# A change to a kernel

A Trainium2 kernel in raw Bass. Each change is traced through the code before it is run; then its result is given, and at the end why.

## The inputs

From the reference program:

~~~python
kernel_name = 'mk_flamingo_gated_d4_seqx_r8_2fc57e'
~~~

The reference program's inputs, by name, type and shape:

~~~text
x: float32 [4, 512, 128]
ctx_1024: float32 [4, 154, 128]
fside_Bx16xSxS2_0: float32 [4, 16, 512, 154]
mask_1x1xSxS2_ik0: int32 [1, 1, 512, 154]
g_xattn: float32 [4]
g_ffn: float32 [4]
L0_xattn_Wq: float32 [128, 128]
L0_xattn_Wk: float32 [128, 128]
L0_xattn_Wv: float32 [128, 128]
L0_xattn_Wo: float32 [128, 128]
L0_xattn_W1: float32 [512, 128]
L0_xattn_b1: float32 [512]
L0_xattn_W2: float32 [128, 512]
L0_xattn_b2: float32 [128]
L0_xattn_g1: float32 [128]
L0_xattn_be1: float32 [128]
L0_xattn_g2: float32 [128]
L0_xattn_be2: float32 [128]
L0_ffn_Wr: float32 [128, 8]
L0_ffn_W1: float32 [8, 128, 512]
L0_ffn_W3: float32 [8, 128, 512]
L0_ffn_W2: float32 [8, 512, 128]
L1_xattn_W_Q: float32 [128, 1024]
L1_xattn_W_K: float32 [128, 1024]
L1_xattn_W_V: float32 [128, 1024]
L1_xattn_W_O: float32 [1024, 128]
L1_ffn_router_w: float32 [16, 128]
L1_ffn_router_bias: float32 [16]
L1_ffn_up_proj: float32 [16, 128, 64]
L1_ffn_gate_proj: float32 [16, 128, 64]
L1_ffn_down_proj: float32 [16, 64, 128]
L1_ffn_sh_gate: float32 [128, 128]
L1_ffn_sh_up: float32 [128, 128]
L1_ffn_sh_down: float32 [128, 128]
L2_xattn_Wq: float32 [128, 128]
L2_xattn_bq: float32 [128]
L2_xattn_Wk: float32 [128, 128]
L2_xattn_bk: float32 [128]
L2_xattn_Wv: float32 [128, 128]
L2_xattn_bv: float32 [128]
L2_xattn_Wo: float32 [128, 128]
L2_xattn_bo: float32 [128]
L2_ffn_Wr: float32 [8, 128]
L2_ffn_W1: float32 [8, 128, 512]
L2_ffn_W2: float32 [8, 512, 128]
L3_xattn_Wk: float32 [128, 128]
L3_xattn_Wv: float32 [128, 128]
L3_xattn_bv: float32 [128]
L3_xattn_Wq: float32 [128, 128]
L3_xattn_bq: float32 [128]
L3_xattn_Wo: float32 [128, 128]
L3_xattn_bo: float32 [128]
L3_ffn_ln1_w: float32 [128]
L3_ffn_ln1_b: float32 [128]
L3_ffn_q_w: float32 [128, 128]
L3_ffn_q_b: float32 [128]
L3_ffn_k_w: float32 [128, 128]
L3_ffn_k_b: float32 [128]
L3_ffn_v_w: float32 [128, 128]
L3_ffn_v_b: float32 [128]
L3_ffn_o_w: float32 [128, 128]
L3_ffn_o_b: float32 [128]
L3_ffn_ln2_w: float32 [128]
L3_ffn_ln2_b: float32 [128]
L3_ffn_router_w: float32 [128, 16]
L3_ffn_fc1_w: float32 [16, 128, 512]
L3_ffn_fc1_b: float32 [16, 512]
L3_ffn_fc2_w: float32 [16, 512, 128]
L3_ffn_fc2_b: float32 [16, 128]
~~~

## The kernel

This version passes the check below. Parts that the changes do not touch are left out, as marked.

~~~python
from contextlib import ExitStack, contextmanager
import numpy as np
import concourse.bass as bass
from concourse import mybir
ALU = mybir.AluOpType
ACT = mybir.ActivationFunctionType
F32 = mybir.dt.float32
I32 = mybir.dt.int32
AX_X = mybir.AxisListType.X
P = 128
B, S, D = 4, 512, 128
NT = B * S // P
TB = S // P
S2 = 154
KM_, KR = 128, S2 - 128
H = 16
# ... lines 17 to 21 left out
LOW = -3.0e38
MASKED = -1.0e30
NOWHERE = 1.0e6
UL2 = 6
PAY = D + 2
# ... lines 27 to 58 left out
    at, cols = 0, []
# ... lines 60 to 67 left out
COLS = ["L0_xattn_g1", "L0_xattn_be1", "L2_xattn_bq", "L2_xattn_bk", "L3_xattn_bq", "L3_ffn_q_b", "L3_ffn_k_b",
# ... lines 69 to 79 left out
    def __init__(self, eng, sem, base=0):
        self.eng, self.sem, self.base, self.i, self.per, self.k = eng, sem, base, 0, 0, 0
    def done(self, ins):
        ins.then_inc(self.sem, 1)
        self.k += 1
    def wait(self):
        self.eng.wait_ge(self.sem, self.i * self.per + (self.base + self.k))
# ... lines 87 to 94 left out
        self.cleared, self.sent, self.back, self.got = 0, 0, [0, 0], 0
@contextmanager
def stage(nc, m, name):
    m.now_sems = []
    def sem(s):
        m.now_sems.append(nc.alloc_semaphore(f"{name}_{s}"))
        return m.now_sems[-1]
    yield sem
    for s in m.last_sems:
        nc.release_semaphore(s)
    m.last_sems = m.now_sems
def clear_last(m, sp):
    for s in m.last_sems:
        sp.sem_clear(s)
def ln_stats_vector(nc, dve, own, stats, tmp, src, var_ready, std_ready, std_count=1):
# ... lines 110 to 139 left out
def attention(nc, m, c):
    nm, dv, tiles, mode = c["name"], c["dv"], c["tiles"], c["mode"]
    W = dv + 1
    n = len(tiles)
    NTL = B * n
    KB = H * dv // P
    OB = 1 if dv == 8 else HG
    OH = H // OB
# ... lines 148 to 150 left out
    NZ = TB if mode == "bias" else 2
    NKM = B if mode == "causal" else 2
    VC = min(512, H * dv)
    COL = dv == 8
    with ExitStack() as ctx:
        sb = lambda s, shape: ctx.enter_context(nc.sbuf_tensor(f"{nm}_{s}", shape, F32))
        ps = lambda s, shape: ctx.enter_context(nc.psum_tensor(f"{nm}_{s}", shape, F32))
        sem = ctx.enter_context(stage(nc, m, nm))
        stats, ln = sb("stats", [P, NT, 6]), sb("ln", [P, 9, NT])
        xn, xnT = sb("xn", [P, 2, D]), sb("xnT", [P, 2, P])
        G = sb("G", [P, B, H, S2])
        Z = sb("Z", [P, NZ, H, S2])
        if mode == "bias":
            room = m.pair[:].rearrange("p a t d -> p (a t d)")[:, 0:H * S2].rearrange("p (h k) -> p h k", k=S2)
            keys_of = [sb("KM", [P, H, S2])[:], room]
        else:
            KM = Z if mode == "mask" else sb("KM", [P, NKM, H, S2])
            keys_of = [KM[:, j] for j in range(NKM)]
        Zr = sb("Zr", [P, 2, HG, RR])
        mask = sb("mask", [P, TB, S2]) if mode == "mask" else None
        mx = sb("mx", [P, 2, H])
        E, Er = sb("E", [P, 2, H, P]), sb("Er", [RR, 2, HG, P])
        KT = E[:].rearrange("p a h q -> p (a h q)")[:, 0:2 * KB * S2].rearrange("p (a j k) -> p a j k", a=2, k=S2)
        V, Vr = sb("V", [P, B, H, W]), sb("Vr", [RR, B, HG, HG * W])
        On, rin, OT = sb("On", [P, H, dv]), sb("rin", [P, H, 1]), sb("OT", [P, KB, P])
# ... lines 176 to 181 left out
        psS, psT, psO = ps("psS", [P, 2, 512]), ps("psT", [P, 2, 512]), ps("psO", [P, 2, 512])
        psM, psY = ps("psM", [P, 512]), ps("psY", [P, 512])
        own_v = sem("own_v")
        var_ready, std_ready = sem("var_ready"), sem("std_ready")
        loaded, bias_in = sem("loaded"), [sem(f"bias_in{i}") for i in range(TB if mode == "bias" else 0)]
        ctr_ready, kv_full, kv_free = sem("ctr_ready"), sem("kv_full"), sem("kv_free")
        r_full, r_free, g_full, g_free, km_ready = sem("r_full"), sem("r_free"), sem("g_full"), sem("g_free"), sem("km_ready")
        xn_ready, x_full, x_done = sem("xn_ready"), sem("x_full"), sem("x_done")
# ... lines 190 to 195 left out
        s_full, s_free, t_full, t_free = sem("s_full"), sem("s_free"), sem("t_full"), sem("t_free")
        o_full, o_free, m_full, m_free = sem("o_full"), sem("o_free"), sem("m_full"), sem("m_free")
        y_full, y_free, z_ready = sem("y_full"), sem("y_free"), sem("z_ready")
        yr_full, yr_free = (sem("yr_full"), sem("yr_free")) if mode == "causal" else (None, None)
        block = ctx.enter_context(nc.Block())
        kv_bank = [psS[:, 0], psS[:, 1], psO[:, 0], psO[:, 1]]
        r_bank = [psM[:], psY[:]]
# ... lines 203 to 213 left out
        def _(sp):
            clear_last(m, sp)
            if mode == "mask":
                sp.dma_start(maski[:], m.mask.rearrange("(i p) k -> p i k", p=P)).then_inc(loaded, 16)
            if mode == "bias":
                for i in range(TB):
                    sp.dma_start(Z[:, i], m.bias[0, :, i * P:(i + 1) * P].rearrange("h p k -> p h k")).then_inc(bias_in[i], 16)
                with sp.Fori(0, B - 1) as b:
                    for i in range(TB):
                        sp.wait_ge(t_full, At(b, i, TB).n(NTT, NTT * (NZ + 1)))
                        sp.dma_start(Z[:, i], m.bias[bass.ds(b + 1, 1), :, i * P:(i + 1) * P].rearrange(
                            "o h p k -> p (o h) k")).then_inc(bias_in[i], 16)
# ... lines 226 to 332 left out
        def _(pe):
# ... lines 334 to 398 left out
            def scores(t, g):
                w = min(GH, H - GH * g)
                hs = slice(GH * g, GH * g + w)
                if g == 0:
                    pe.wait_ge(x_done, t.n(1, 1))
                pe.wait_ge(s_free, t.n(NG, g + 1))
                last = pe.matmul(psS[:, g % 2, 0:w * S2], xnT[:, t.par],
                                 G[:, t.among(1), hs].rearrange("p o h k -> p (o h k)"), start=True, stop=mode != "causal")
                if mode == "causal":
                    last = pe.matmul(psS[:, g % 2, 0:w * S2], bqr[:],
                                     KM[:, t.among(1), hs].rearrange("p o h k -> p (o h k)"), start=False, stop=True)
                last.then_inc(s_full, 1)
            def turn_x(t):
                pe.wait_ge(xn_ready, t.n(1, 1))
                pe.wait_ge(m_free, t.n(NV, NV))
                pe.wait_ge(x_done, t.n(1, 0)) if not t.static() or t.r >= 1 else None
                pe.transpose(psM[:, 0:P], xn[:, t.par], m.ident).then_inc(x_full, 1)
# ... lines 416 to 425 left out
            def project(t):
# ... lines 427 to 449 left out
            def values(t, g):
# ... lines 451 to 505 left out
        def _(dve):
# ... lines 507 to 549 left out
            def normalise(t):
                at = t.b * TB + tiles[t.k]
                at = slice(at, at + 1) if t.static() else bass.ds(at, 1)
                src, mean, r = m.X[:, at].rearrange("p o d -> p (o d)"), ln[:, 0, at], ln[:, 1, at]
                if mode == "bias":
                    nc.vector.tensor_scalar(m.XN[:, at].rearrange("p o d -> p (o d)"), src, mean, r, ALU.subtract, ALU.mult)
                dve.wait_ge(x_full, t.n(1, 1))
                nc.vector.tensor_scalar(xn[:, t.par], src, mean, r, ALU.subtract, ALU.mult).then_inc(xn_ready, 1)
            def maxima(t, g):
                w = min(GH, H - GH * g)
                if g == 0:
                    if mode == "bias":
                        dve.wait_ge(bias_in[t.k], t.b * 16 + 16)
                    dve.wait_ge(t_full, t.n(NTT, NTT))
                    dve.wait_ge(z_ready, t.n(2 * HG, 2 * HG))
                dve.wait_ge(s_full, t.n(NG, 2 * NG + g + 1))
                nc.vector.memset(pad[:, t.k * NG + g:t.k * NG + g + 1], 0.0)
                for hh in range(w):
                    h = GH * g + hh
                    add = Z[:, t.k, h] if mode == "bias" else mask[:, t.k] if mode == "mask" else m.causal[tiles[t.k]]
# ... lines 570 to 573 left out
            def residual(t):
                at = t.b * TB + tiles[t.k]
                at = slice(at, at + 1) if t.static() else bass.ds(at, 1)
                x = m.X[:, at, :].rearrange("p o d -> p (o d)")
                dve.wait_ge(y_full, t.n(1, 2))
                if mode == "causal" and t.k == 0:
                    own.done(nc.vector.tensor_copy(ys[:], psY[:, 0:D]))
                    own.wait()
                if mode == "bias":
                    x1 = m.X1[:, at, :].rearrange("p o d -> p (o d)")
                    dve.wait_ge(xn_ready, t.n(1, 1))
                    nc.vector.tensor_tensor(x1, psY[:, 0:D], m.XN[:, at].rearrange("p o d -> p (o d)"), ALU.add
                                            ).then_inc(y_free, 1)
                else:
                    nc.vector.scalar_tensor_tensor(x, psY[:, 0:D], m.gate(c["gate"]), x, ALU.mult, ALU.add
                                                   ).then_inc(y_free, 1)
                if mode == "causal" and t.k == n - 1:
                    dve.wait_ge(yr_full, t.b + 1)
                    for i in range(2):
                        at = t.b * TB + i
                        at = slice(at, at + 1) if t.static() else bass.ds(at, 1)
                        x = m.X[:, at, :].rearrange("p o d -> p (o d)")
                        last = nc.vector.scalar_tensor_tensor(x, psY[:, 0:D], m.gate(c["gate"]), x, ALU.mult, ALU.add)
                    last.then_inc(yr_free, 1)
            def divide(t, o):
# ... lines 599 to 604 left out
                else:
                    dve.wait_ge(o_full, t.n(OB, 2 * OB + o + 1))
                    out = psO[:, bank, 0:OH * W].rearrange("p (h d) -> p h d", d=W)
                hs = slice(o * OH, (o + 1) * OH)
                own.done(nc.vector.reciprocal(rin[:, hs], out[:, :, dv:W]))
                own.wait()
                nc.vector.tensor_tensor(On[:, hs], out[:, :, 0:dv], rin[:, hs].broadcast_to([P, OH, dv]), ALU.mult
                                        ).then_inc(o_free, 1)
            def step(t):
                u, o = t + -2, t + -1
                for g in range(NG):
                    if (t + 1).exists(NTL):
                        maxima(t + 1, g)
                    if COL and g == 1 and u.exists(NTL):
                        divide(u, 0)
                    if not COL and 1 <= g <= OB and o.exists(NTL):
                        divide(o, g - 1)
                    if g == 2 and (t + 2).exists(NTL):
                        normalise(t + 2)
                    if not COL and g == 3 and u.exists(NTL):
                        residual(u)
                if COL and u.exists(NTL):
                    residual(u)
            def around(i):
                if i is not None:
                    own.loop(i, n * OB + (mode == "causal"))
# ... lines 631 to 636 stand in the diff
        ps = lambda s, shape: ctx.enter_context(nc.psum_tensor(f"{name}_{s}", shape, F32))
        sem = ctx.enter_context(stage(nc, m, name))
        stats, ln = sb("stats", [P, NT, 6]), sb("ln", [P, 9, NT])
        psT = ps("psT", [P, NT // TB, 512])
        own_v, var_ready, std_ready = sem("own_v"), sem("var_ready"), sem("std_ready")
        x_ready, t_full, xt_ready = sem("x_ready"), sem("t_full"), sem("xt_ready")
        if router:
            r = Router(nc, sb, ps, sem, m, router)
        block = ctx.enter_context(nc.Block())
        @block.sync
        def _(sp):
            clear_last(m, sp)
            if name == "L0n1":
                sp.wait_ge(m.rest_loaded, 16 * (len(KEPT) - NFIRST))
        @block.scalar
        def _(act):
            act.wait_ge(var_ready, 1)
            nc.scalar.activation(ln[:, 8], ln[:, 7], ACT.Sqrt).then_inc(std_ready, 1)
            for c in range(NT // TB if turn else 0):
                act.wait_ge(t_full, c + 1)
                dst_t = m.XT[:, c * 512:(c + 1) * 512]
                if w is None:
                    nc.scalar.copy(dst_t, psT[:, c]).then_inc(xt_ready, 1)
                else:
                    nc.scalar.activation(dst_t, psT[:, c], ACT.Identity, bias=b, scale=w).then_inc(xt_ready, 1)
            if router:
                r.scalar(act)
        @block.tensor
        def _(pe):
            for t in range(NT if turn else 0):
                pe.wait_ge(x_ready, t + 1)
                last = pe.transpose(psT[:, t // TB, (t % TB) * P:(t % TB + 1) * P], dst[:, t], m.ident)
                if t % TB == TB - 1:
                    last.then_inc(t_full, 1)
            if router:
                r.tensor(pe, xt_ready)
        @block.vector
        def _(dve):
            own = Own(dve, own_v)
            ln_stats_vector(nc, dve, own, stats, ln, src, var_ready, std_ready)
            for t in range(NT):
                nc.vector.tensor_scalar(dst[:, t], src[:, t], ln[:, 0, t:t + 1], ln[:, 1, t:t + 1], ALU.subtract, ALU.mult
                                        ).then_inc(x_ready, 1)
            if router:
                r.vector(dve, own)
class Router:
    def __init__(self, nc, sb, ps, sem, m, c):
        self.nc, self.m, self.c = nc, m, c
        E = c["E"]
# ... lines 686 to 695 left out
    def tensor(self, pe, xt_ready):
        c, m = self.c, self.m
        for t in range(NT):
            pe.wait_ge(xt_ready, t // TB + 1)
            last = pe.matmul(self.psL[:, t], m.XT[:, t * P:(t + 1) * P], c["w"], start=(t == 0), stop=(t == NT - 1),
                             skip_group_check=True)
# ... lines 702 to 713 left out
        last = nc.scalar.activation(v[:, 3], v[:, 2], ACT.Exp)
# ... lines 715 to 790 left out
            step(nc.vector.tensor_scalar(m.slot_share[:], v[:, 6:8], m.gate(c["gate"]), None, ALU.mult))
# ... lines 792 to 811 left out
        step(nc.vector.tensor_tensor(self.be[:, 2], self.be[:, 1], m.const["rows"].broadcast_to([P, NBLOCKS]), ALU.add))
        step(nc.vector.tensor_copy(m.block_rows[:], self.be[:, 2]))
    def positions(self, dve, own, step):
# ... lines 815 to 818 left out
        for k in range(ks):
            sums = self.psC[:, k, 256:256 + n].rearrange("p (t e) -> p t e", e=E)
# ... lines 821 to 834 left out
def experts(nc, m, name, c):
    EB, split, J = c["w1"].shape[0], c.get("split", 1), c["w1"].shape[2] // P
    C = NT // TB
    U = min(4, EB)
    glu = "w3" in c
    acc = c["dst"]
    with ExitStack() as ctx:
        sb = lambda s, shape: ctx.enter_context(nc.sbuf_tensor(f"{name}_{s}", shape, F32))
        ps = lambda s, shape: ctx.enter_context(nc.psum_tensor(f"{name}_{s}", shape, F32))
        sem = ctx.enter_context(stage(nc, m, name))
# ... lines 845 to 850 left out
        psY = ps("psY", [P, 2 * split, 512])
        w_in = [sem(f"w_in{u}") for u in range(U)]
        a_full, a_free, b_full, b_free = sem("a_full"), sem("a_free"), sem("b_full"), sem("b_free")
        y_full, y_free, part = sem("y_full"), sem("y_free"), sem("part")
        block = ctx.enter_context(nc.Block())
# ... lines 856 to 865 left out
        def _(sp):
            clear_last(m, sp)
            for u in range(U):
                load(sp, lambda a: a[u], u)
            if EB > U:
                with sp.Fori(0, EB // U - 1) as i:
                    for u in range(U):
                        sp.wait_ge(y_full, i * (U * C) + ((u + 1) * C + 2))
                        load(sp, lambda a: a[bass.ds(i * U + (U + u), 1)].rearrange(
                            "o p f -> p (o f)" if len(a.shape) == 3 else "o p j f -> p (o j) f"), u)
# ... lines 876 to 942 left out
                def gate(k):
                    for j in range(J):
                        x = n.take()
                        bank = j % 2 if J > 1 else k % 2
                        dve.wait_ge(a_free, x + 3)
                        dve.wait_ge(b_full, x + 1)
                        nc.vector.tensor_tensor(h[:, k % 2, j], h[:, k % 2, j], psB[:, bank], ALU.mult).then_inc(b_free, 1)
# ... lines 950 to 983 left out
    slots, results = m.slots[c["key"]], m.results[c["key"]]
    cleared, sent0, back0 = m.cleared, m.sent, list(m.back)
# ... lines 986 to 988 left out
    m.back = [back0[p] + TOT // 2 * per[p] for p in range(2)]
    with ExitStack() as ctx:
        sb = lambda s, shape: ctx.enter_context(nc.sbuf_tensor(f"{name}_{s}", shape, F32))
        ps = lambda s, shape: ctx.enter_context(nc.psum_tensor(f"{name}_{s}", shape, F32))
        sem = ctx.enter_context(stage(nc, m, name))
# ... lines 994 to 1001 left out
        psT, psA, psY = ps("psT", [P, 2, 512]), ps("psA", [P, 2, 512]), ps("psY", [P, 2, 512])
# ... lines 1003 to 1008 left out
        t_full, t_free = sem("t_full"), sem("t_free")
# ... lines 1010 to 1012 left out
        y_full, y_free, y_ready, summed = sem("y_full"), sem("y_free"), sem("y_ready"), sem("summed")
        block = ctx.enter_context(nc.Block())
# ... lines 1015 to 1138 left out
                def gate(k):
                    w = units[k][2] * P
                    for j in range(J):
                        x = n.take()
                        dve.wait_ge(a_free, x + 3)
                        dve.wait_ge(b_full, x + (2 * J + 1))
                        nc.vector.tensor_tensor(h[:, k % 2, j, 0:w], h[:, k % 2, j, 0:w], psB[:, j % 2, 0:w], ALU.mult
                                                ).then_inc(b_free, 1)
# ... lines 1147 to 1211 left out
def add_layer(nc, m, name, src, gate, w=None, b=None):
    with ExitStack() as ctx:
        own_v = ctx.enter_context(stage(nc, m, name))("own")
        block = ctx.enter_context(nc.Block())
        @block.sync
        def _(sp):
            clear_last(m, sp)
        @block.vector
        def _(dve):
            own = Own(dve, own_v)
            if w is not None:
                own.done(nc.vector.tensor_tensor(src[:], src[:], w.unsqueeze(1).broadcast_to([P, NT, D]), ALU.mult))
                own.wait()
                own.done(nc.vector.tensor_tensor(src[:], src[:], b.unsqueeze(1).broadcast_to([P, NT, D]), ALU.add))
                own.wait()
            nc.vector.scalar_tensor_tensor(m.X[:], src[:], m.gate(gate), m.X[:], ALU.mult, ALU.add)
def single_head(nc, m):
    nm, w = "L3x", m.w
    SC = 1.0 / float(np.sqrt(np.float32(D)))
    BK = B * S2
    with ExitStack() as ctx:
        sb = lambda s, shape: ctx.enter_context(nc.sbuf_tensor(f"{nm}_{s}", shape, F32))
        ps = lambda s, shape: ctx.enter_context(nc.psum_tensor(f"{nm}_{s}", shape, F32))
        sem = ctx.enter_context(stage(nc, m, nm))
        stats, ln = sb("stats", [P, NT, 6]), sb("ln", [P, 9, NT])
        xnT = sb("xnT", [P, 2, 512])
        KT, G, V, Vr = sb("KT", [P, BK]), sb("G", [P, BK]), sb("V", [P, B, D]), sb("Vr", [KR, B, D])
        bqr, nmx, nms = sb("bqr", [P, P]), sb("nmx", [P, 2, TB]), sb("nms", [P, 2, TB])
        rs, rin = sb("rs", [P, 2, TB]), sb("rin", [P, 2, TB])
        pr = sb("pr", [P, 2, TB, S2])
        PT, PTr, OT = sb("PT", [P, 512]), sb("PTr", [KR, 512]), sb("OT", [P, 512])
        psX, psS, psP, psPr = ps("psX", [P, 512]), ps("psS", [P, 2, 512]), ps("psP", [P, 512]), ps("psPr", [P, 512])
        psO, psY, psK = ps("psO", [P, 512]), ps("psY", [P, 512]), ps("psK", [P, 512])
        own_v, var_ready, std_ready = sem("own_v"), sem("var_ready"), sem("std_ready")
        b_ready, k_full, k_done, g_full, g_done, v_full, v_done = (
            sem(s) for s in ("b_ready", "k_full", "k_done", "g_full", "g_done", "v_full", "v_done"))
        xn_ready, x_full, xt_done = sem("xn_ready"), sem("x_full"), sem("xt_done")
        s_full, m_ready, e_ready, p_ready = sem("s_full"), sem("m_ready"), sem("e_ready"), sem("p_ready")
# ... lines 1250 to 1255 left out
        def _(sp):
            clear_last(m, sp)
# ... lines 1258 to 1377 left out
def self_attention(nc, m, d):
# ... lines 1379 to 1385 left out
    max_parts = nc.dram_tensor("max_parts", (B * HG, 3, HG, S), BF).ap()
    with ExitStack() as ctx0:
        VW = H * (DH + 1) + 24
# ... lines 1389 to 1459 left out
            def _(sp):
                clear_last(m, sp)
                sp.wait_ge(lo_ready, C)
                for i in range(3):
                    sp.dma_start(q_parts[i].rearrange("j p t -> p j t"), parts[:, 0, i:i + 1].broadcast_to([P, 3, NT * P])
                                 ).then_inc(stored, 16)
                sp.wait_ge(lo_ready, 2 * C)
                sp.dma_start(k_parts.rearrange("s p t -> p s t"), parts[:, 1]).then_inc(stored, 16)
                sp.wait_ge(stored, 64)
        with ExitStack() as ctx:
# ... lines 1470 to 1480 left out
            E = sb("E", [P, 2, HG, EW])
# ... lines 1482 to 1557 left out
            def _(pool):
                with pool.Fori(0, B) as i:
                    for r in range(4):
                        g = At(i, r)
                        pool.wait_ge(av_full, g.n(1, 1))
                        nc.gpsimd.tensor_copy(VG[:, g.par], V[:, bass.ds(i * TB, TB), r * HG * (DH + 1):r * HG * (DH + 1) + VW4]
                                              ).then_inc(vg_ready, 1)
            @block.tensor
            def _(pe):
# ... lines 1567 to 1573 left out
                def scores(g, h):
                    if h == 0:
                        pe.wait_ge(stack_in[g.slot], g.b * ND + ND)
                    for k, group in enumerate(SG):
                        pe.wait_ge(s_free, g.n(12, 3 * h + k + 1))
                        tiles = place(group, lambda t: (t + 1) * P)
                        for n, (t, at, wd) in enumerate(tiles):
                            pe.matmul(psS[:, k, at:at + wd], QS[0:TR, g.slot, h, t * P:(t + 1) * P], KS[0:TR, g.slot, h, 0:wd],
                                      start=(n == 0), stop=False, skip_group_check=True)
                            last = pe.matmul(psS[:, k, at + wd - P:at + wd], identb[:], trilb[:], start=False,
                                             stop=(n == len(tiles) - 1), skip_group_check=True)
                        last.then_inc(s_full, 1)
                def shifted(g, h):
                    if h == 0:
                        pe.wait_ge(max_in[g.par], g.i * 32 + 16 * (g.r // 2 + 1))
                    for k, group in enumerate(TG):
                        pe.wait_ge(t_free, g.n(12, 3 * h + k + 1))
                        tiles = place(group, lambda t: (TB - t) * P)
# ... lines 1592 to 1597 left out
                def values(g, j):
                    if j == 0:
                        pe.wait_ge(t_free, g.n(12, 15))
                        pe.wait_ge(vg_ready, g.n(1, 1))
                        pe.wait_ge(og_done, g.n(1, 1))
                    for h in range(HG):
                        last = pe.matmul(psO[32 * h:32 * h + 32, j * P:S], VG[:, g.par, j, h * (DH + 1):h * (DH + 1) + 32],
                                         E[:, g.par, h, EO[j]:EO[j] + S - j * P], start=(j == 0), stop=(j == TB - 1),
                                         skip_group_check=True)
                    if j == TB - 1:
                        last.then_inc(av_full, 1)
# ... lines 1609 to 1654 left out
            def _(act):
# ... lines 1656 to 1679 left out
                for b in range(B):
# ... lines 1681 to 1683 left out
                    nc.scalar.copy(OT[:, b % 2], psT[:, b % 2]).then_inc(ot_done, 1)
            @block.vector
            def _(dve):
# ... lines 1687 to 1690 left out
                own.wait()
                nc.vector.tensor_copy(triub[:], m.const["triu"]).then_inc(const_ready, 1)
                def maxima(g, h):
                    for k, group in enumerate(SG):
                        dve.wait_ge(s_full, g.n(12, 3 * h + k + 1))
# ... lines 1696 to 1698 left out
                def cut_maxima(g):
# ... lines 1700 to 1703 left out
                    own.wait()
                    own.done(nc.vector.tensor_copy(mparts[:, :, 0], mr[:, 0]))
                    own.wait()
                    own.done(nc.vector.tensor_tensor(mr[:, 1], mr[:, 0], mparts[:, :, 0], ALU.subtract))
                    own.wait()
                    own.done(nc.vector.tensor_copy(mparts[:, :, 1], mr[:, 1]))
                    own.wait()
                    nc.vector.tensor_tensor(mparts[:, :, 2], mr[:, 1], mparts[:, :, 1], ALU.subtract).then_inc(mp_ready, 1)
                    dve.wait_ge(mp_ready, g.n(1, 1))
                def divide(g):
# ... lines 1714 to 1716 left out
                    nc.vector.reciprocal(rin[:], out[:, :, :, DH:DH + 1]).then_inc(rin_done, 1)
                    dve.wait_ge(rin_done, g.n(1, 1))
                    rows = bass.ds(g.b * TB, TB) if not isinstance(g.b, int) else slice(g.b * TB, (g.b + 1) * TB)
# ... lines 1720 to 1733 left out
                    else:
                        own.end((NGR - 4) // 4)
                over_steps(dve, step, around)
                for b in range(B):
                    dve.wait_ge(y_full, b + 1)
                    x = m.XN[:, b * TB:(b + 1) * TB].rearrange("p t d -> p (t d)")
                    nc.vector.tensor_tensor(x, x, psS[:, b % 2], ALU.add).then_inc(y_done, 1)
def stage_list(nc, m, d, upto):
    w = m.w
    def share(E, split):
        return lambda i, U, u, q, t: m.comb[:, t, bass.ds(i * (U * split) + (u * split + q), 1)]
    attention(nc, m, dict(name="L0", dv=8, tiles=range(TB), mode="bias", gate=0, clear=["L0"],
                          wq=w["L0_xattn_Wq"][:], wk=w["L0_xattn_Wk"][:], wv=w["L0_xattn_Wv"][:],
                          wo=w["L0_xattn_Wo"][:].unsqueeze(1)))
    norm_transpose(nc, m, "L0n1", m.X1, m.XN, m.col("L0_xattn_g1"), m.col("L0_xattn_be1"))
    experts(nc, m, "L0h", dict(w1=d["L0_xattn_W1"].unsqueeze(0), w2=d["L0_xattn_W2"].unsqueeze(0), act=ACT.Gelu,
                               b1=d["L0_xattn_b1"].unsqueeze(0), b2=lambda i, U, u: m.row("L0_xattn_b2"),
                               dst=m.X1, share=lambda *a: m.ones[:, 0:1]))
    norm_transpose(nc, m, "L0n2", m.X1, m.XN, turn=False)
    add_layer(nc, m, "L0a", m.XN, 0, m.wide("L0_xattn_g2"), m.wide("L0_xattn_be2"))
    if upto == 0: return
    norm_transpose(nc, m, "L0r", m.X, m.XN, router=dict(E=8, kind="L0", w=w["L0_ffn_Wr"][:], gate=4, comb=m.comb[:, :, 0:8]))
# ... lines 1756 to 1764 stand in the diff
                               dst=m.X, share=lambda *a: m.gate(5)))
    experts(nc, m, "L1f", dict(w1=d["L1_ffn_gate_proj"], w3=d["L1_ffn_up_proj"], w2=d["L1_ffn_down_proj"], act=ACT.Silu,
                               dst=m.X, share=share(16, 2), split=2))
    if upto == 3: return
    attention(nc, m, dict(name="L2", dv=8, tiles=[2, 3], mode="causal", gate=2, clear=[],
                          wq=w["L2_xattn_Wq"][:], wk=w["L2_xattn_Wk"][:], wv=w["L2_xattn_Wv"][:],
                          wo=w["L2_xattn_Wo"][:].unsqueeze(1)))
    if upto == 4: return
    norm_transpose(nc, m, "L2r", m.X, m.XN, router=dict(E=8, kind="L2", w=w["L2_ffn_Wr"][:], gate=6, comb=m.comb[:, :, 0:8]))
    routed_experts(nc, m, "L2f", dict(w1=d["L2_ffn_W1"], w2=d["L2_ffn_W2"], act=ACT.Silu, rows=m.XN,
                                      U=UL2, chunks=[BT], blocks=NBLOCKS, key="L2"))
    if upto == 5: return
    single_head(nc, m)
    if upto == 6: return
    norm_transpose(nc, m, "L3n0", m.X, m.XN, turn=False)
    norm_transpose(nc, m, "L3n1", m.XN, m.X1, m.col("L3_ffn_ln1_w"), m.col("L3_ffn_ln1_b"))
    self_attention(nc, m, d)
    norm_transpose(nc, m, "L3r", m.XN, m.X1, m.col("L3_ffn_ln2_w"), m.col("L3_ffn_ln2_b"),
                   router=dict(E=16, kind="L3", w=w["L3_ffn_router_w"][:], gate=7, comb=m.comb[:]))
    add_layer(nc, m, "L3a", m.XN, 7)
    routed_experts(nc, m, "L3f", dict(w1=d["L3_ffn_fc1_w"], w2=d["L3_ffn_fc2_w"], b1=d["L3_ffn_fc1_b"], b2=d["L3_ffn_fc2_b"],
                                      act=ACT.Gelu, rows=m.X1, scale=m.col("L3_ffn_ln2_w"), bias=m.col("L3_ffn_ln2_b"),
                                      U=8, chunks=[2], key="L3"))
# ... lines 1788 to 1826 left out
def setup(nc, ctx, m, d):
# ... lines 1828 to 1840 left out
    rows, cols = sb("rows", [P, len(ROWS), D]), sb("cols", [P, len(COLS)])
# ... lines 1842 to 1850 left out
    m.block_rows = ctx.enter_context(nc.sbuf_tensor("block_rows", [P, NBLOCKS], I32))
    m.slots = {k: nc.dram_tensor("slots" + k, (n, PAY), F32).ap()
               for k, n in (("L0", 8 * CAP0), ("L2", NBLOCKS * BLOCK), ("L3", 16 * CAP3))}
    m.results = {k: nc.dram_tensor("results" + k, (2 * NT * P, D), F32).ap() for k in m.slots}
# ... lines 1855 to 1858 left out
    m.zeroed = ctx.enter_context(nc.semaphore("zeroed"))
    m.empty_ready = ctx.enter_context(nc.semaphore("empty_ready"))
    m.w = {}
    for k in KEPT:
        shape = list(d[k].shape)
# ... lines 1864 to 1866 left out
    loaded, gates_in = ctx.enter_context(nc.semaphore("loaded")), ctx.enter_context(nc.semaphore("gates_in"))
# ... lines 1868 to 1888 left out
        def _(dve):
            nc.vector.memset(m.empty[:, :, 0:D], 0.0).then_inc(m.empty_ready, 1)
            nc.vector.memset(m.empty[:, :, D:D + 1], NOWHERE).then_inc(m.empty_ready, 1)
            nc.vector.memset(m.empty[:, :, D + 1:PAY], 0.0).then_inc(m.empty_ready, 1)
        @block.scalar
        def _(act):
            act.dma_start(gates[:, 0:4], d["g_xattn"].broadcast_to([P, 4])).then_inc(gates_in, 16)
            act.dma_start(gates[:, 4:8], d["g_ffn"].broadcast_to([P, 4])).then_inc(gates_in, 16)
            act.wait_ge(gates_in, 32)
            nc.scalar.activation(gates[:], gates[:], ACT.Tanh).then_inc(tanh_done, 1)
            act.wait_ge(tanh_done, 1)
# ... lines 1900 to 1909 left out
            def _(sp):
                sp.dma_start(out.rearrange("t p d -> p t d"), res[:]).then_inc(stored, 16)
                sp.wait_ge(stored, 16)
# ... lines 1913 to 1929 left out
~~~

## The check

Each version is built for the chip and then run in the instruction-level simulator with its race detector on. The run must end, and the outputs must be finite and agree with the reference within bounds. A version can fail by a data race, a semaphore race, a deadlock, NaN or inf, wrong values, a read of memory that it has not written, or a refusal by the build. The simulator fills memory that was never written with NaN and refuses most reads of bytes that still belong to an earlier tile. The race detector takes semaphore waits and drains, with what follows from them, as order. Queue order serves between TensorE's matmuls and transposes, except in the row-tile case below; on another engine it does not order a compute instruction's write after an earlier compute instruction's read, whatever the distance. It also counts as data races, when nothing orders them, two engines on one PSUM bank and 32-partition quadrant, reads included; two matmuls from different row tiles of one tiling mode into one bank and quadrant; and two Pool instructions in which different Q7 cores both read or both write the same 16 partitions, the cores being counted from each operand's start partition. A wait on an engine's compute instruction covers its earlier compute instructions. Most reads of SBUF or PSUM bytes last written under another tensor's name are refused, padding included.

## Change 1, to the kernel above

~~~diff
--- before.py
+++ after.py
@@ -631,6 +631,326 @@
                 else:
                     own.end(B - 2)
             over_steps(dve, step, around)
+def wide_attention(nc, m, c):
+    nm, gate = c["name"], c["gate"]
+    DV, KM, KB = 64, S2 - 32, 8
+    NU = NT // 2
+    SIGN = -0.125
+    with ExitStack() as ctx:
+        sb = lambda s, shape: ctx.enter_context(nc.sbuf_tensor(f"{nm}_{s}", shape, F32))
+        ps = lambda s, shape: ctx.enter_context(nc.psum_tensor(f"{nm}_{s}", shape, F32))
+        sem = ctx.enter_context(stage(nc, m, nm))
+        stats, ln = sb("stats", [P, NT, 6]), sb("ln", [P, 9, NT])
+        xn, xnT = sb("xn", [P, 2, D]), sb("xnT", [P, 2, 2 * P])
+        G = sb("G", [P, B, H, S2])
+        Z = sb("Z", [P, 2, H, S2])
+        KT = Z[:].rearrange("p a h k -> p (a h k)").rearrange("p (j k) -> p j k", j=KB)
+        Er = sb("Er", [P, 2, 4, P])
+        PT, PTr = sb("PT", [P, 2, H, 2 * P]), sb("PTr", [P, 2, 4, 2 * P])
+        OT = sb("OT", [P, 2, KB, 2 * P])
+        V = m.pair[:].rearrange("p a t d -> p (a t d)").rearrange("p (b f) -> p b f", b=B)
+        Vr = m.XN[:].rearrange("p t d -> p (t d)")[:, 0:B * 256].rearrange("p (b f) -> p b f", b=B)
+        mask = sb("mask", [P, TB, S2])
+        maski = ctx.enter_context(nc.sbuf_tensor(f"{nm}_maski", [P, TB, S2], I32))
+        nmx, sums, rin = sb("nmx", [P, 2, H]), sb("sums", [P, 2, H]), sb("rin", [P, 2, H])
+        psS, psT, psO = ps("psS", [P, 2, 512]), ps("psT", [P, 2, 512]), ps("psO", [P, 2, 512])
+        psM, psY = ps("psM", [P, 512]), ps("psY", [P, 512])
+        own_v = sem("own_v")
+        var_ready, std_ready, loaded = sem("var_ready"), sem("std_ready"), sem("loaded")
+        k_full, k_done, v_in, v_out = sem("k_full"), sem("k_done"), sem("v_in"), sem("v_out")
+        r_in, r_out, g_in, g_out0, g_out1 = sem("r_in"), sem("r_out"), sem("g_in"), sem("g_out0"), sem("g_out1")
+        xn_ready, x_full, x_done = sem("xn_ready"), sem("x_full"), sem("x_done")
+        s_full, reduced, exp_done, rin_done, norm_done = (
+            sem("s_full"), sem("reduced"), sem("exp_done"), sem("rin_done"), sem("norm_done"))
+        t_full, t_free, o_full, o_free = sem("t_full"), sem("t_free"), sem("o_full"), sem("o_free")
+        y_full, y_free = sem("y_full"), sem("y_free")
+        block = ctx.enter_context(nc.Block())
+        kv_bank = [psS[:, 0], psS[:, 1], psO[:, 0], psO[:, 1]]
+        r_bank = [psM, psY]
+        g_bank = [psT, psO]
+        wk, wv, wq, wo = c["wk"], c["wv"], c["wq"], c["wo"]
+        ctx_all = m.ctxT[:].rearrange("p b k -> p (b k)")
+        NG3 = 6
+        heads3 = lambda g: slice(3 * g, min(3 * g + 3, H))
+        G3 = 3
+        @block.sync
+        def _(sp):
+            clear_last(m, sp)
+            sp.dma_start(maski[:], m.mask.rearrange("(i p) k -> p i k", p=P)).then_inc(loaded, 16)
+        @block.gpsimd
+        def _(pool):
+            for key in c["clear"]:
+                pool.wait_ge(m.empty_ready, 3)
+                table = m.slots[key]
+                r = table.shape[0] // P
+                pool.dma_start(table.rearrange("(p r) d -> p r d", p=P), m.empty[:].broadcast_to([P, r, PAY])).then_inc(m.zeroed, 16)
+                m.cleared += 1
+                for k, done in enumerate(m.returned):
+                    half = m.results[key][k * NT * P:(k + 1) * NT * P].rearrange("(p r) d -> p r d", p=P)
+                    pool.dma_start(half, m.empty[:, :, 0:D].broadcast_to([P, NT, D])).then_inc(done, 16)
+                    m.back[k] += 1
+            for t in range(NT):
+                pool.wait_ge(rin_done, t + 1)
+                if t >= 2:
+                    pool.wait_ge(t_full, 5 * (t - 2) + 5)
+                for g in range(4):
+                    h = slice(4 * g, 4 * g + 4)
+                    a, r0 = g // 2, 2 * (g % 2)
+                    r = rin[:, t % 2, h]
+                    zz = Z[:, t % 2, h, 0:KM]
+                    nc.gpsimd.tensor_tensor(zz, zz, r.unsqueeze(2).broadcast_to([P, 4, KM]), ALU.mult).then_inc(norm_done, 1)
+                    for q in range(2):
+                        er = Er[:, t % 2, 2 * a + q].rearrange("p (r k) -> p r k", k=32)[:, r0:r0 + 2]
+                        zr = Z[:, t % 2, 4 * g + q:4 * g + q + 3:2, KM:S2]
+                        rr = rin[:, t % 2, 4 * g + q:4 * g + q + 3:2]
+                        nc.gpsimd.tensor_tensor(er, zr, rr.unsqueeze(2).broadcast_to([P, 2, 32]), ALU.mult).then_inc(norm_done, 1)
+        @block.tensor
+        def _(pe):
+            for j in range(KB):
+                for f in range(2):
+                    n = 2 * j + f
+                    if n >= 4:
+                        pe.wait_ge(k_done, n - 3)
+                    pe.matmul(kv_bank[n % 4][:, 0:2 * S2], wk[:, j * P:(j + 1) * P], ctx_all[:, f * 2 * S2:(f + 1) * 2 * S2],
+                              start=True, stop=True).then_inc(k_full, 1)
+            for b in range(B):
+                for j in range(2):
+                    n = 2 * b + j
+                    if n < 4:
+                        pe.wait_ge(k_done, 13 + n)
+                    else:
+                        pe.wait_ge(v_out, n - 3)
+                    pe.matmul(kv_bank[n % 4][0:KM, :], m.ctxT[:, b, 0:KM], wv[:, j * 512:(j + 1) * 512], start=True, stop=True
+                              ).then_inc(v_in, 1)
+                if b >= 2:
+                    pe.wait_ge(r_out, b - 1)
+                for r in range(4):
+                    cols = wv.rearrange("p (a r f) -> p a r f", a=2, r=4)[:, :, r]
+                    last = pe.matmul(r_bank[b % 2][32 * r:32 * r + 32, 0:256].rearrange("p (a f) -> p a f", a=2), m.ctxT[:, b, KM:S2], cols,
+                                     start=True, stop=True, skip_group_check=True)
+                last.then_inc(r_in, 1)
+            pe.wait_ge(v_out, 2 * B)
+            pe.wait_ge(k_done, 2 * KB)
+            for b in range(B):
+                for g in range(G3):
+                    n = G3 * b + g
+                    if n >= 2:
+                        pe.wait_ge(g_out0, n - 1)
+                        pe.wait_ge(g_out1, n - 1)
+                    js = range(3 * g, min(3 * g + 3, KB))
+                    for j in js:
+                        for a in range(2):
+                            at = (j - js[0]) * S2
+                            last = pe.matmul(g_bank[n % 2][:, a, at:at + S2], wq[64 * a:64 * a + 64, j],
+                                             KT[64 * a:64 * a + 64, j, b * S2:(b + 1) * S2],
+                                             start=(j == js[0]), stop=(j == js[-1]), skip_group_check=True)
+                    last.then_inc(g_in, 1)
+            pe.wait_ge(r_out, B)
+            pe.wait_ge(g_out0, G3 * B)
+            pe.wait_ge(g_out1, G3 * B)
+            def turn_x(u):
+                pe.wait_ge(xn_ready, u + 1)
+                if u >= 1:
+                    pe.wait_ge(x_done, u)
+                for i in range(2):
+                    last = pe.transpose(psM[:, i * P:(i + 1) * P], xn[:, i], m.ident)
+                last.then_inc(x_full, 1)
+            def scores(t, g):
+                if g == 0 and t % 2 == 0:
+                    pe.wait_ge(x_done, t // 2 + 1)
+                n = NG3 * t + g
+                if n >= 2:
+                    pe.wait_ge(reduced, n - 1)
+                hs = heads3(g)
+                w = hs.stop - hs.start
+                pe.matmul(psS[:, n % 2, 0:w * S2], xnT[:, (t // 2) % 2, (t % 2) * P:(t % 2 + 1) * P],
+                          G[:, t // TB, hs].rearrange("p h k -> p (h k)"), start=True, stop=True).then_inc(s_full, 1)
+            def turn_probs(t, k):
+                n = 5 * t + k
+                pe.wait_ge(norm_done, 12 * t + (3 * k + 1 if k < 4 else 12))
+                if n >= 2:
+                    pe.wait_ge(t_free, n - 1)
+                for j in range(4):
+                    if k < 4:
+                        last = pe.transpose(psT[0:KM, n % 2, j * P:(j + 1) * P], Z[:, t % 2, 4 * k + j, 0:KM], m.ident)
+                    else:
+                        last = pe.transpose(psT[:, n % 2, j * P:(j + 1) * P], Er[:, t % 2, j], m.ident)
+                last.then_inc(t_full, 1)
+            def values(u, half):
+                b = u // 2
+                pe.wait_ge(t_free, 10 * u + 10)
+                n = 4 * u + 2 * half
+                if n >= 2:
+                    pe.wait_ge(o_free, n)
+                for q in (2 * half, 2 * half + 1):
+                    for a in range(2):
+                        for p in range(2):
+                            h = 8 * a + 2 * q + p
+                            pe.matmul(psO[64 * p:64 * p + 64, q % 2, 256 * a:256 * a + 256], V[0:KM, b, h * DV:(h + 1) * DV],
+                                      PT[0:KM, u % 2, h], start=(a == 0), stop=False, skip_group_check=True)
+                for q in (2 * half, 2 * half + 1):
+                    rows = slice(32 * q, 32 * q + 32)
+                    for a in range(2):
+                        for p in range(2):
+                            last = pe.matmul(psO[64 * p:64 * p + 64, q % 2, 256 * a:256 * a + 256],
+                                             Vr[rows, b, (2 * a + p) * DV:(2 * a + p + 1) * DV],
+                                             PTr[rows, u % 2, 2 * a + p], start=False, stop=(a == 1), skip_group_check=True)
+                    last.then_inc(o_full, 1)
+            def project(t):
+                u = t // 2
+                pe.wait_ge(o_free, 4 * u + 4)
+                if t >= 1:
+                    pe.wait_ge(y_free, t)
+                for j in range(KB):
+                    last = pe.matmul(psY[:, (t % 2) * D:(t % 2 + 1) * D], OT[:, u % 2, j, (t % 2) * P:(t % 2 + 1) * P], wo[:, j],
+                                     start=(j == 0), stop=(j == KB - 1), skip_group_check=True)
+                last.then_inc(y_full, 1)
+            turn_x(0)
+            for s in range(NT + 8):
+                t, x, y, v = s, s - 2, s - 6, s - 4
+                if s % 2 == 0 and s + 2 < NT:
+                    turn_x(s // 2 + 1)
+                for g in range(NG3):
+                    k = {0: 0, 1: 1, 2: 2, 4: 3}.get(g)
+                    if k is not None and 0 <= x < NT:
+                        turn_probs(x, k)
+                    if t < NT:
+                        scores(t, g)
+                    if g == 1 and 0 <= v < NT:
+                        values(v // 2, v % 2)
+                    if g == 3 and 0 <= y < NT:
+                        project(y)
+                if 0 <= x < NT:
+                    turn_probs(x, 4)
+        @block.scalar
+        def _(act):
+            for n in range(2 * KB):
+                act.wait_ge(k_full, n + 1)
+                j, f = divmod(n, 2)
+                nc.scalar.mul(KT[:, j, f * 2 * S2:(f + 1) * 2 * S2], kv_bank[n % 4][:, 0:2 * S2], SIGN).then_inc(k_done, 1)
+            act.wait_ge(var_ready, 1)
+            nc.scalar.activation(ln[:, 8], ln[:, 7], ACT.Sqrt).then_inc(std_ready, 1)
+            for n in range(2 * B):
+                act.wait_ge(v_in, n + 1)
+                b, j = divmod(n, 2)
+                nc.scalar.copy(V[0:KM, b, j * 512:(j + 1) * 512], kv_bank[n % 4][0:KM, :]).then_inc(v_out, 1)
+            for b in range(B):
+                for g in range(G3):
+                    n = G3 * b + g
+                    w = min(3, KB - 3 * g)
+                    act.wait_ge(g_in, n + 1)
+                    nc.scalar.copy(G[:, b].rearrange("p (j a) k -> p j a k", a=2)[:, 3 * g:3 * g + w, 0],
+                                   g_bank[n % 2][:, 0, 0:w * S2].rearrange("p (j k) -> p j k", k=S2)).then_inc(g_out0, 1)
+            def turned_x(u):
+                act.wait_ge(x_full, u + 1)
+                if u >= 2:
+                    act.wait_ge(s_full, NG3 * 2 * (u - 1))
+                nc.scalar.copy(xnT[:, u % 2], psM[:, 0:2 * P]).then_inc(x_done, 1)
+            turned_x(0)
+            for s in range(NT + 8):
+                t, v = s, s - 4
+                if s % 2 == 0 and s + 2 < NT:
+                    turned_x(s // 2 + 1)
+                for g in range(NG3):
+                    if t < NT:
+                        if g == 0 and t >= 2:
+                            act.wait_ge(rin_done, t - 1)
+                        act.wait_ge(reduced, NG3 * t + g + 1)
+                        hs = heads3(g)
+                        for h in range(hs.start, hs.stop):
+                            last = nc.scalar.activation(Z[:, t % 2, h], Z[:, t % 2, h], ACT.Exp, scale=-1.0,
+                                                        bias=nmx[:, t % 2, h:h + 1], accum_out=sums[:, t % 2, h:h + 1])
+                        if g == NG3 - 1:
+                            last.then_inc(exp_done, 1)
+                    if g in (2, 4) and 0 <= v < NT:
+                        u = v // 2
+                        n = 4 * u + 2 * (v % 2) + (g == 4)
+                        act.wait_ge(o_full, n + 1)
+                        if u >= 2:
+                            act.wait_ge(y_full, 2 * (u - 2) + 2)
+                        q = n % 4
+                        nc.scalar.copy(OT[:, u % 2].rearrange("p (a q) f -> p a q f", a=2)[:, :, q],
+                                       psO[:, q % 2].rearrange("p (a f) -> p a f", a=2)).then_inc(o_free, 1)
+        @block.vector
+        def _(dve):
+            own = Own(dve, own_v)
+            dve.wait_ge(loaded, 16)
+            own.done(nc.vector.tensor_copy(mask[:], maski[:]))
+            own.wait()
+            own.done(nc.vector.tensor_scalar(mask[:], mask[:], 0.0, -MASKED, ALU.is_equal, ALU.mult))
+            ln_stats_vector(nc, dve, own, stats, ln, m.X, var_ready, std_ready)
+            def normalise(u):
+                if u >= 1:
+                    dve.wait_ge(x_full, u)
+                for i in range(2):
+                    t = 2 * u + i
+                    last = nc.vector.tensor_scalar(xn[:, i], m.X[:, t], ln[:, 0, t:t + 1], ln[:, 1, t:t + 1],
+                                                   ALU.subtract, ALU.mult)
+                last.then_inc(xn_ready, 1)
+            normalise(0)
+            for b in range(B):
+                dve.wait_ge(r_in, b + 1)
+                nc.vector.tensor_copy(Vr[:, b], r_bank[b % 2][:, 0:256]).then_inc(r_out, 1)
+            for b in range(B):
+                for g in range(G3):
+                    n = G3 * b + g
+                    w = min(3, KB - 3 * g)
+                    dve.wait_ge(g_in, n + 1)
+                    nc.vector.tensor_copy(G[:, b].rearrange("p (j a) k -> p j a k", a=2)[:, 3 * g:3 * g + w, 1],
+                                          g_bank[n % 2][:, 1, 0:w * S2].rearrange("p (j k) -> p j k", k=S2)).then_inc(g_out1, 1)
+            def reduce(t, g):
+                if t >= 2:
+                    if g == 0:
+                        dve.wait_ge(exp_done, t - 1)
+                    last_k = min((3 * g + 2) // 4, 3)
+                    dve.wait_ge(t_full, 5 * (t - 2) + last_k + 1)
+                    dve.wait_ge(norm_done, 12 * (t - 2) + 3 * last_k + 3)
+                n = NG3 * t + g
+                dve.wait_ge(s_full, n + 1)
+                hs = heads3(g)
+                for h in range(hs.start, hs.stop):
+                    at = (h - hs.start) * S2
+                    last = nc.vector.tensor_tensor_reduce(Z[:, t % 2, h], psS[:, n % 2, at:at + S2], mask[:, t % TB], 1.0, -LOW,
+                                                          ALU.add, ALU.min, nmx[:, t % 2, h:h + 1])
+                last.then_inc(reduced, 1)
+            def invert(t):
+                dve.wait_ge(exp_done, t + 1)
+                if t >= 2:
+                    dve.wait_ge(norm_done, 12 * (t - 1))
+                nc.vector.reciprocal(rin[:, t % 2], sums[:, t % 2]).then_inc(rin_done, 1)
+            def keep_probs(t, k):
+                u = t // 2
+                n = 5 * t + k
+                if k == 0 and u >= 2:
+                    dve.wait_ge(o_full, 4 * (u - 2) + 4)
+                dve.wait_ge(t_full, n + 1)
+                cols = slice((t % 2) * P, (t % 2 + 1) * P)
+                if k < 4:
+                    last = nc.vector.tensor_copy(PT[0:KM, u % 2, 4 * k:4 * k + 4, cols],
+                                                 psT[0:KM, n % 2].rearrange("p (h q) -> p h q", h=4))
+                else:
+                    last = nc.vector.tensor_copy(PTr[:, u % 2, :, cols], psT[:, n % 2].rearrange("p (h q) -> p h q", h=4))
+                last.then_inc(t_free, 1)
+            def residual(t):
+                dve.wait_ge(y_full, t + 1)
+                nc.vector.scalar_tensor_tensor(m.X[:, t], psY[:, (t % 2) * D:(t % 2 + 1) * D], m.gate(gate), m.X[:, t],
+                                               ALU.mult, ALU.add).then_inc(y_free, 1)
+            for s in range(NT + 8):
+                t, x, y = s, s - 2, s - 6
+                if 0 <= t - 1 < NT:
+                    invert(t - 1)
+                if s % 2 == 0 and s + 2 < NT:
+                    normalise(s // 2 + 1)
+                for g in range(NG3):
+                    k = {0: 0, 1: 1, 2: 2, 4: 3}.get(g)
+                    if k is not None and 0 <= x < NT:
+                        keep_probs(x, k)
+                    if t < NT:
+                        reduce(t, g)
+                    if g == 4 and 0 <= y < NT:
+                        residual(y)
+                if 0 <= x < NT:
+                    keep_probs(x, 4)
 def norm_transpose(nc, m, name, src, dst, w=None, b=None, router=None, turn=True):
     with ExitStack() as ctx:
         sb = lambda s, shape: ctx.enter_context(nc.sbuf_tensor(f"{name}_{s}", shape, F32))
@@ -1756,9 +2076,9 @@
     routed_experts(nc, m, "L0f", dict(w1=d["L0_ffn_W1"], w3=d["L0_ffn_W3"], w2=d["L0_ffn_W2"], act=ACT.Silu, rows=m.XN,
                                       U=4, chunks=[3, 2], key="L0"))
     if upto == 1: return
-    attention(nc, m, dict(name="L1", dv=64, tiles=range(TB), mode="mask", gate=1, clear=["L2", "L3"],
-                          wq=w["L1_xattn_W_Q"][:], wk=w["L1_xattn_W_K"][:], wv=w["L1_xattn_W_V"][:],
-                          wo=w["L1_xattn_W_O"][:]))
+    wide_attention(nc, m, dict(name="L1", gate=1, clear=["L2", "L3"],
+                               wq=w["L1_xattn_W_Q"][:], wk=w["L1_xattn_W_K"][:], wv=w["L1_xattn_W_V"][:],
+                               wo=w["L1_xattn_W_O"][:]))
     if upto == 2: return
     norm_transpose(nc, m, "L1r", m.X, m.XN, router=dict(E=16, kind="L1", w=w["L1_ffn_router_w"][:], gate=5, comb=m.comb[:]))
     experts(nc, m, "L1s", dict(w1=d["L1_ffn_sh_gate"], w3=d["L1_ffn_sh_up"], w2=d["L1_ffn_sh_down"], act=ACT.Silu,
~~~

### Trace

1. Hunks. Hunk 1 adds `wide_attention`: new SBUF tensors (stats, ln, xn, xnT, G, Z, Er, PT, PTr, OT, mask, maski, nmx, sums, rin), views on `m.pair` (V) and `m.XN` (Vr), eight PSUM banks (psS, psT, psO two each, psM, psY), about 30 semaphores, and programs for five engines. Hunk 2 replaces the L1 `attention` call by `wide_attention` with gate 1 and clear L2, L3.

2. Space, per partition. Z is 2·16·154·4 = 19712 bytes, G 39424, PT 2·16·256·4 = 32768, PTr 8192, OT 16384, Er 4096, mask and maski 2464 each, xnT 2048, xn 1024, and the rest about 1.4 KiB. The sum is about 130 KB. The removed stage held G 39424, Z 19712, E 16384, V 4·16·65·4 = 16640, On, OT and more. The resident total is in omitted lines, so no verdict comes from space.

3. Keys. n = 0..15, banks n%4, and `k_done >= n-3` frees the bank written by n-4. KT lies on Z: 8·154·4 = 4928 columns, and Z has 4928. Width 2·S2 = 308 fits a bank. `KT[:, j, f*308:...]` needs 616 columns per j: with `rearrange("p (j k) -> p j k", j=KB)`, k = 4928/8 = 616. This closes.

4. Values. n < 4 waits `k_done >= 13+n`: bank n was last used by key 12+n, done at 13+n. Output is 126 rows: KM = S2-32 = 122, so rows 0..121, columns 512. For n >= 4 the wait is `v_out >= n-3`. Remainder: `m.ctxT[:, b, 122:154]` is 32 columns and lands at partitions 32r, so four column tiles of K = 128 share row tile 0; column tiles may share a bank. The moving view has a=2, r=4, f=128: 256 columns. For r, a: wv column 512a+128r+f, hence head 8a+2r+p. Vr column a·128+p·64+d. In `values`, `(2*a+p)*DV` on rows 32q gives head 8a+2q+p. It agrees.

5. Does `r_bank` collide? psM for b even, psY for odd; DVE copies under `r_in`, and b >= 2 waits `r_out >= b-1`. `r_bank[b % 2][:, 0:256]` is a plain tensor slice. turn_x follows `r_out >= B`. m.XN and m.pair: the last block used m.XN as rows in L0f; Block ends separate the stages as far as printed. L1r rewrites XN before reading it.

6. G. `wq[64*a:64*a+64, j]` against KT rows 64a: two row tiles, K = 64. a=0 writes `g_bank[n%2][:, 0]`, a=1 writes bank 1, so different row tiles use different banks. Successive n alternate psT and psO, and within one n bank 0 only sees row tile 0. Reuse waits both g_out. psO's first use is n=1, when `v_out >= 8` has been waited. ACT reads bank 0 while DVE reads bank 1. Head = 2j+a goes to G[:, b] viewed (j a). start on the first j clears the bank bits; later j find disjoint columns clear. Width 462 fits.

7. Is KT overwritten early? DVE `reduce(0, 0)` writes Z after s_full, whose matmul follows all G matmuls on the queue; a wait on an engine's compute instruction covers its earlier compute instructions. G copies reach PE through g_out0/1 waits. Closed.

8. turn_x/normalise. `normalise(u)` waits `x_full >= u` before overwriting xn; transposes wait xn_ready; psM waits x_done. ACT writes xnT[:, u%2] after `s_full >= 12(u-1)`, covering the scores of u-2. PE `scores` at even t waits x_done t//2+1. In the static order, s=0 turns x 1 and s=2 needs it. Closed. `normalise(0)` reads ln after ln_stats_vector, as norm_transpose does without a further wait.

9. Scores: n alternates psS banks; `reduced >= n-1`. At n=0, psS was freed by v_out. heads3(5) is slice(15,16), one head. tensor_tensor_reduce argument order is (out, in0, in1, scale, scalar, op0, op1, accum). Sign: KT is scaled by -0.125, so psS is minus the score; the mask is `is_equal 0` times -MASKED = +1e30; min seeded with +3e38 gives nmx = -max; Exp with scale -1 and bias nmx gives exp(s - max). A mask entry of zero means excluded. Adding +1e30 to the negated score excludes it. A fully masked row gives equal 1e30 entries: exp(0), uniform.

10. Does DVE read the mask unordered? `own.done(...tensor_scalar(mask...))` has no `own.wait()` at once. The body of `ln_stats_vector` is omitted, but it takes `own`; it must wait on own counts for its stats, and `wait` uses `base + k`, which includes this increment. Later reduce instructions also wait on s_full, downstream of xn_ready from the DVE itself, issued after the mask. A wait on that covers the earlier mask write. Closed.

11. reduce's rewrite of Z[t%2] at t >= 2. Readers of Z(t-2): ACT's in-place Exp, Pool tensor_tensor and PE transposes. Group g reaches head 3g+2, last_k = (3g+2)//4: g=0→0, 1→1, 2→2, 3→2, 4→3, 5→3. `t_full >= 5(t-2)+last_k+1` covers transpose k; `norm_done >= 12(t-2)+3last_k+3` covers the er reads. nmx is covered by `exp_done >= t-1`.

12. Does this deadlock? At step s=t, x=t-2. PE issues turn_probs(x,0) before scores(t,0); reduce(t,0) needs t_full 5x+1; turn_probs needs norm_done, from Pool after rin_done x+1, from invert at s=x+1. reduce(t,1) needs k=1, issued at g=1. reduce(t,2) needs k=2; g=4 needs k=3, issued at g=4 before scores(t,4). keep_probs mirrors the order. Pool for t=x waits t_full 5(x-2)+5, from step x. turn_probs(x,4) waits norm_done 12x+12. No cycle.

13. Pool operands. er takes Er index 2a+q, columns r0·32..; zr takes heads 4g+q, 4g+q+2. With h = 8a+2r+p, g=2a+r0/2, r=r0: head 8a+2r0+q = 4g+q, and next +2. The slice end `4*g+q+3` at g=3, q=1 is 16: heads 13, 15. Transposed Er[j] puts 32r+k on partitions, with j=2a+p. Matches PTr.

14. zz in-place on Pool keeps partitions per core. The next instructions read columns KM.., disjoint. Z from ACT is ordered through exp_done → rin_done. Transpose k waits 12t+3k+1: zz of group k. ACT accum sums: `rin_done >= t-1` before rewriting. rin: invert waits `norm_done >= 12(t-1)`, covering t-2.

15. values. For half: `o_free >= n`, n = 4u+2half. psO[q%2]: q=0,1 then 2,3. Each matmul has K = 122, output partitions 64p, so column tiles 0 and 64. Then remainders K = 32 at rows 32q: row tiles 0, 32, 64, 96. The first pair loop uses the full-height row tile; the second uses q's own row tile for bank q%2. In half 1, q=2 follows bank 0's release. q=0 and q=1 use different banks. The 128-row and 32-row tiles on one bank are different tiling modes; the race rule names one tiling mode. start at a=0 clears bank and two quadrants; p=0 and p=1 are different quadrants; a=1 overwrites clear columns, then the remainder accumulates. Right.

16. First values call at s=4: `t_free >= 10u+10`; u=0 needs 10, keep_probs(1,4) at s=3. v=5 uses half 1. PE at s=4, g=1 half 0 waits `o_free >= 4u`; s=4 values(0,0), released at g=2 and 4. At s=6, values(1,0) and project(0) at g=3 needs o_free 4. PT(u%2) is rewritten after `o_full >= 4(u-2)+4`; at s=6 k=0 for x=4, u=2, needs o_full 4, issued at s=5. OT rewrite at u waits y_full 2(u-2)+2: u=2, v=8→s=8 needs y_full 2, projected at s=6, 7. OT index a·4+q is heads 8a+2q+p, j=4a+q. Closed.

17. psY halves: `y_free >= t` orders PE after DVE; project starts clear the bank but the other half is already read. residual writes m.X[t] that normalise reads only for later tiles; the same tile's normalise is covered by residual's wait on y_full, since PE had waited xn_ready for it before project(t).

18. Stationary padding: PSUM rows 122..127 are never read, since copies use 0:KM. V rows likewise.

19. Forecast. No fault survives. The riskiest access is the row-tile mix in psO, closed by q%2 giving each 32-row tile its own bank and by `pe.wait_ge(o_free, n)`. Residual risk lies in omitted lines: space, and the shapes of wq and wo. A pass is forecast.

Verdict before the run: it passes the check (chance of passing: 66 in 100).

### Result

The version passed the check. It also gave the right result on a Trainium2 chip.

## Why change 1 passed

A near version failed with a data race:

~~~text
PsumBankConflict: PSUM bank conflict (core 0): PE WRITE(L1_psY) and the earlier DVE READ(L1_psY) both use PSUM bank 7, partitions 0-31, and nothing orders them: the earlier instruction is DVE instruction #1724 and engine PE is only synchronized with DVE instructions through #1723.
[cut]
~~~

From that version to this one:

~~~diff
--- before.py
+++ after.py
@@ -800,6 +800,6 @@
                 u = t // 2
                 pe.wait_ge(o_free, 4 * u + 4)
-                if t >= 2:
-                    pe.wait_ge(y_free, t - 1)
+                if t >= 1:
+                    pe.wait_ge(y_free, t)
                 for j in range(KB):
                     last = pe.matmul(psY[:, (t % 2) * D:(t % 2 + 1) * D], OT[:, u % 2, j, (t % 2) * P:(t % 2 + 1) * P], wo[:, j],
~~~

The place where it could most easily have broken is `psY`. Both projection halves, `psY[:, (t % 2) * D:(t % 2 + 1) * D]`, lie in one 512-column fp32 bank, so alternating halves is not double buffering. `project(t)` writes on TensorE the half that `residual(t - 1)` does not read, but in the same bank and 32-partition quadrants. The check, and the Trainium skill's page on PSUM, count that as a conflict whatever the columns.

The guard is `if t >= 1:` with `pe.wait_ge(y_free, t)`. Each `residual` increments `y_free` once, so the count t means that residuals 0 to t-1 have finished, including the read of the other half.

The near version waited only for `t - 1`, and only from t = 2. That orders `project(t)` after `residual(t - 2)`, the last reader of the same half, but gives no order against `residual(t - 1)`, which can run beside it where no other wait orders the two. The message fits: a PE write to `L1_psY` against DVE read #1724, with PE synchronized only through #1723, one DVE instruction short. The message does not name the tiles; the pair is likely `project(t)` and `residual(t - 1)`. The deciding rule comes from the message and the skill page. This version also gave the right result on a chip; the near version on a chip is not run.

The trace in hindsight. Step 17 closes the deciding place with `y_free >= t`, but supports it with the accumulate bits: "project starts clear the bank". A start clears bits, not data; what needs the wait is two engines in one bank and quadrant. Step 19 ranks `psO` as riskiest instead, and its "each 32-row tile its own bank" holds only within one half: with `q % 2`, q = 0 and q = 2 share a bank, and the `o_free` wait separates them.

Step 4: "Output is 126 rows" is false; it is 122, as its own next words say. Step 16: "v=8→s=8" is false; `v = s - 4` gives v = 4. Also step 16: "PE at s=4, g=1 half 0 waits" is false; n = 0 there and `if n >= 2` skips it, with `psO` already freed by the `g_out0` and `g_out1` waits.

Step 10 guesses at the left-out `ln_stats_vector`, though its `s_full` argument stands alone. Step 18: "PSUM rows 122..127 are never read" is too broad; `keep_probs(t, 4)` reads all rows of `psT[:, n % 2]`, which the `Er` transposes have written. Steps 2 and 19 left space and weight shapes open; the build settles both.

To carry over. When two halves of one PSUM bank are alternated between TensorE writes and another engine's reads, check that the write waits for the latest read of the other half too, not only of its own half.
